# A change to a kernel

A Trainium2 kernel in raw Bass. Each change is traced through the code before it is run; then its result is given, and at the end why.

## The inputs

From the reference program:

~~~python
kernel_name = 'mk_sandwich_d1_jaxref_r4_7a4c79'
_drawn_inputs = setup_inputs
def setup_inputs(seed: int=0):
    np.random.seed(seed)
    _w = jnp.asarray
    def _L0_attn_setup():
        import jax, jax.numpy as jnp
        import numpy as np
        B, N, D = (8, 256, 256)
        H = 16
        HD = D // H
        key = jax.random.key(seed)
        ks = jax.random.split(key, 5)
        s = 0.02
        return {'x': jax.random.normal(ks[0], (B, N, D), dtype=jnp.float32), 'w_attn': jax.random.normal(ks[1], (D, 3 * D), dtype=jnp.float32) * s, 'b_attn': jnp.zeros((3 * D,), dtype=jnp.float32), 'w_proj': jax.random.normal(ks[2], (D, D), dtype=jnp.float32) * s, 'b_proj': jnp.zeros((D,), dtype=jnp.float32)}
    _L0_attn_in = _L0_attn_setup()
    def _L0_ffn_setup():
        import jax, jax.numpy as jnp
        import numpy as np
        D_IN, D_HID = (256, 1024)
        def _ternary(key, shape):
            return jax.random.randint(key, shape, -1, 2).astype(jnp.float32)
        def _tlin(x, w, s):
            return jnp.einsum('bsi,oi->bso', x, w) * s
        key = jax.random.key(seed)
        ks = jax.random.split(key, 12)
        inv = lambda fan: 1.0 / np.sqrt(fan).astype(np.float32)
        return {'x': jax.random.normal(ks[0], (4, 512, D_IN), dtype=jnp.float32), 'w1_w': _ternary(ks[1], (D_HID, D_IN)), 'w1_s': jax.random.uniform(ks[2], (D_HID,), dtype=jnp.float32) * inv(D_IN), 'w2_w': _ternary(ks[3], (D_HID, D_IN)), 'w2_s': jax.random.uniform(ks[4], (D_HID,), dtype=jnp.float32) * inv(D_IN), 'h1_w': _ternary(ks[5], (D_HID, D_HID)), 'h1_s': jax.random.uniform(ks[6], (D_HID,), dtype=jnp.float32) * inv(D_HID), 'h2_w': _ternary(ks[7], (D_HID, D_HID)), 'h2_s': jax.random.uniform(ks[8], (D_HID,), dtype=jnp.float32) * inv(D_HID), 'w3_w': _ternary(ks[9], (D_IN, D_HID)), 'w3_s': jax.random.uniform(ks[10], (D_IN,), dtype=jnp.float32) * inv(D_HID)}
    _L0_ffn_in = _L0_ffn_setup()
    _d = {'L0_attn_x': _L0_attn_in['x'], 'L0_attn_w_attn': _L0_attn_in['w_attn'], 'L0_attn_b_attn': _L0_attn_in['b_attn'], 'L0_attn_w_proj': _L0_attn_in['w_proj'], 'L0_attn_b_proj': _L0_attn_in['b_proj'], 'L0_ffn_w1_w': _L0_ffn_in['w1_w'], 'L0_ffn_w1_s': _L0_ffn_in['w1_s'], 'L0_ffn_w2_w': _L0_ffn_in['w2_w'], 'L0_ffn_w2_s': _L0_ffn_in['w2_s'], 'L0_ffn_h1_w': _L0_ffn_in['h1_w'], 'L0_ffn_h1_s': _L0_ffn_in['h1_s'], 'L0_ffn_h2_w': _L0_ffn_in['h2_w'], 'L0_ffn_h2_s': _L0_ffn_in['h2_s'], 'L0_ffn_w3_w': _L0_ffn_in['w3_w'], 'L0_ffn_w3_s': _L0_ffn_in['w3_s']}
    _x0 = _d['L0_attn_x']
    _d['L0_attn_x'] = jax.random.normal(jax.random.fold_in(jax.random.key(seed), 1), (1, 4096, 256), dtype=_x0.dtype)
    del _x0
    return _d
def setup_inputs(seed=0):
    import zlib
    import numpy as np
    out = dict(_drawn_inputs(seed))
    spreads = {'L0_attn_b_attn': (0.0, 0.1), 'L0_attn_b_proj': (0.0, 0.1)}
    factors = {}
    for name, (base, spread) in spreads.items():
        noise = np.random.default_rng([zlib.crc32(name.encode()), seed]).standard_normal(out[name].shape)
        drawn = base * np.exp(spread * noise) if base else spread * noise
        out[name] = jnp.asarray(drawn.astype(out[name].dtype))
    for name, factor in factors.items():
        out[name] = (out[name] * factor).astype(out[name].dtype)
    return out
~~~

## The kernel

This version passes the check below. Parts that the changes do not touch are left out, as marked.

~~~python
from contextlib import ExitStack
import concourse.bass as bass
from concourse import mybir
F32 = mybir.dt.float32
BF = mybir.dt.bfloat16
FR = mybir.dt.float32r
I32 = mybir.dt.int32
ALU = mybir.AluOpType
ACT = mybir.ActivationFunctionType
AX = mybir.AxisListType
T = 4096
D = 256
H = 16
HD = 16
F = 1024
CW = 512
NC = T // CW
GH = 4
NG = H // GH
SLOTS = 4
PBN = 8
LSTEP = 3
# ... lines 23 to 52 stand in the diff
        self.e = e
        self.seen = {}
    def wait_ge(self, sem, value):
        if self.seen.get(sem.name, 0) < value:
            self.e.wait_ge(sem, value)
            self.seen[sem.name] = value
def row_max_times():
    clock = [0.0]
    for u, (g, c) in enumerate(UNITS):
        for kt in range(LENGTH[u]):
# ... lines 63 to 69 left out
    due = []
# ... lines 71 to 73 left out
        low = to_clock(max(BEGIN[NC - 1] - MARGIN, BEGIN[u - 3] + 2))
# ... lines 75 to 78 left out
    due = [to_step(v) for v in due[::-1]]
    for i in range(1, len(due)):
# ... lines 81 to 92 stand in the diff
    def advance(upto):
        nonlocal chunk, called, queued, at
        said = ""
        t = min(at, upto)
# ... lines 97 to 102 stand in the diff
                called += 1
                if called == CHUNK_CALLS + (0 if chunk else AHEAD_CALLS):
                    chunk, called = chunk + 1, 0
            while queued < len(due) and due[queued] < t:
                said += "p"
                queued += 1
            if t >= upto:
                break
            t = min(t + 0.1, upto)
        at = t
        turns.append(said)
    step = 0
    for u in range(NU):
        if u and NC <= u + SLOTS - 1 < NU:
            unloaded.append(u + SLOTS - 1)
        for kt in range(LENGTH[u]):
            loads.append([])
# ... lines 120 to 155 stand in the diff
    h2hi = nc.dram_tensor("h2_hi", (F, F), F32, kind="Internal").ap()
    lows = {n: nc.dram_tensor(f"low_{n}", shape, F32, kind="Internal").ap()
# ... lines 158 to 160 left out
    with ctx:
        def sb(name, shape, dt=F32):
            return ctx.enter_context(nc.sbuf_tensor(name, shape, dt))
        def sem(name):
            return ctx.enter_context(nc.semaphore(name))
        base = -(-nc.sbuf_base // 32) * 32
        sb("area", [128, 18432 + 16384 + 8192 + 8704])
        def at(name, first, n, dt=F32):
# ... lines 169 to 176 stand in the diff
        wst = at("wst", A0 + 14336 + 3072, 1024, FR)
        h2r = at("h2r", A1, 8192, FR)
# ... lines 179 to 184 left out
        accs = sb("accs", [128, 1])
        one = sb("one", [128, 1])
        flag = sb("flag", [1, 1])
# ... lines 188 to 194 stand in the diff
        stats = sb("stats", [128, 4, 6])
        mv = sb("mv", [128, 4, 2])
# ... lines 197 to 222 stand in the diff
        H1 = wres[:, 4096:12288].rearrange("p (k n) -> p k n", k=8)
        W3 = wres[:, 12288:14336].rearrange("p (k n) -> p k n", k=8)
        H2 = h2r[:, :].rearrange("p (k n) -> p k n", k=8)
        WP = tail[:, 0:512].rearrange("p (k n) -> p k n", k=2)
# ... lines 227 to 235 left out
        XX = [late3[:, 1024 * b:1024 + 1024 * b].rearrange("p (i d) -> p i d", i=4)
              for b in range(2)]
        YY = late3[:, 2048:3072].rearrange("p (i d) -> p i d", i=4)
        OT = late3[:, 3072:4096].rearrange("p (k t) -> p k t", k=2)
        ZZ = late3[:, 3072:4096].rearrange("p (i d) -> p i d", i=4)
        BP = late3[:, 4096:4352]
# ... lines 242 to 246 left out
        HA = [har[:, 4096 * i:4096 * i + 4096].rearrange("p (k t) -> p k t", k=8) for i in range(2)]
        HB = [hbr[:, 4096 * i:4096 * i + 4096].rearrange("p (k t) -> p k t", k=8) for i in range(2)]
        WL = wlr[:, :]
        s_id = sem("s_id")
        s_w = sem("s_w")
        s_c = sem("s_c")
        s_g = sem("s_g")
        s_ko = sem("s_ko")
# ... lines 255 to 257 left out
        s_vv = sem("s_vv")
        s_pw = sem("s_pw")
        s_xn = sem("s_xn")
# ... lines 261 to 271 stand in the diff
        s_kl = [sem(f"s_k{g}") for g in range(NG)]
        s_ql = [sem(f"s_q{s}") for s in range(SLOTS)]
        s_ap = sem("s_ap")
        s_mx = sem("s_mx")
        s_mt = sem("s_mt")
        s_ms = sem("s_ms")
        s_mw = [sem("s_mw0"), sem("s_mw1")]
        s_mr = [sem(f"s_mr{s}") for s in range(SLOTS)]
        s_sT = sem("s_sT")
        s_ex = sem("s_ex")
        s_pv = sem("s_pv")
# ... lines 283 to 293 left out
        s_fl = sem("s_fl")
# ... lines 295 to 344 left out
        bank_of = {}
        def tensor_program(e):
            w = Lane(e)
            ring_free = [(s_c, 4)] * len(MXB)
            taken = 0
            def take(what):
# ... lines 351 to 416 stand in the diff
                yield
                for i in range(4):
                    w.wait_ge(s_on, 2 * n + 2)
# ... lines 420 to 427 stand in the diff
                g, c = UNITS[u]
                off = 128 * max(0, kt - 4 * c)
                w.wait_ge(s_ex, 4 * step + 4)
                w.wait_ge(s_oc, u)
                w.wait_ge(s_ve, 4 * (kt // 4) + 4)
# ... lines 433 to 439 left out
            def beat(n):
                for kind in turns[n]:
                    next(chunks if kind == "c" else maxima)
# ... lines 443 to 450 left out
            step = 0
# ... lines 452 to 479 stand in the diff
                    step += 1
# ... lines 481 to 487 stand in the diff
                    next(early, None)
# ... lines 489 to 493 left out
            w.wait_ge(s_ex, NSC)
# ... lines 495 to 502 left out
            def take(what):
                nonlocal taken
                r = taken % 8
                taken += 1
                bank_of[what] = ps[:, r, :]
                if free8[r]:
                    w.wait_ge(*free8[r])
                return r, bank_of[what]
# ... lines 511 to 598 left out
        def vector_program(e):
# ... lines 600 to 622 left out
            def turned(c):
                X = INX[c % 2]
                w.wait_ge(s_x[c % 2], 16 * (c // 2 + 1))
                yield from norm_steps([X[:, i, :] for i in range(4)])
                yield
                for i in range(4):
                    w.wait_ge(s_pw, norms)
                    e.tensor_scalar(X[:, i, :], X[:, i, :], mv[:, i, 0:1], rstd[:, i:i + 1],
# ... lines 631 to 682 stand in the diff
                                yield
            def row_max(u, c, n):
                bank = bank_of["rows", u]
# ... lines 686 to 706 stand in the diff
                dn = DN0 if n == 0 else DN
                for k in range(2):
                    w.wait_ge(s_in[b], 32 * (n // 2 + 1))
                    w.wait_ge(s_dr[b], 256 * (n // 2 + 1))
                    e.tensor_tensor(OT[:, k, :], OT[:, k, :], dn[:, k, :],
                                    ALU.mult).then_inc(s_on, 1)
                    yield
                for i in range(4):
                    w.wait_ge(s_pj, 4 * n + i + 1)
# ... lines 716 to 722 stand in the diff
                yield from norm_steps([YY[:, i, :] for i in range(4)])
                for i in range(4):
                    w.wait_ge(s_pw, norms)
                    e.tensor_scalar(YY[:, i, :], YY[:, i, :], mv[:, i, 0:1], rstd[:, i:i + 1],
                                    ALU.subtract, ALU.mult).then_inc(s_yn, 1)
# ... lines 728 to 751 left out
            def beat(n):
                for kind in turns[n]:
                    next(chunks if kind == "c" else maxima)
            early = iter(())
# ... lines 756 to 769 stand in the diff
                        next(early, None)
            for _ in early:
                pass
            def two_parts(bank, dst, n, j, m):
                w.wait_ge(s_sp, 24 * n + j + 1)
                e.tensor_tensor(dst[1][:, m, :], bank, dst[0][:, m, :],
                                ALU.subtract).then_inc(s_sq, 1)
# ... lines 777 to 809 left out
            for n in range(NC):
# ... lines 811 to 838 left out
                for i in range(4):
                    w.wait_ge(s_l4, 4 * n + i + 1)
                    w.wait_ge(s_pj, 4 * min(n + 2, NC))
                    e.tensor_tensor(ZZ[:, i, :], bank_of["w3", n, i][:, 0:D], S3,
                                    ALU.mult).then_inc(s_z, 1)
# ... lines 844 to 846 left out
        def scalar_program(e):
            w = Lane(e)
# ... lines 849 to 860 stand in the diff
                    if kind == "qk":
# ... lines 862 to 875 stand in the diff
                if u >= 2:
                    w.wait_ge(s_os[u % 2], os_done(u - 2))
                e.copy(OB[:, u % 2, :], ps[:, OUB, :]).then_inc(s_oc, 1)
            def split():
                for n, name, src, res, kk, ks, js in split_tiles():
# ... lines 881 to 888 stand in the diff
                    e.copy(flat(HI) if res is None else res[:, ks, js],
# ... lines 890 to 900 left out
            def beat(n):
                for kind in turns[n]:
                    next(chunks if kind == "c" else maxima)
            step = 0
# ... lines 905 to 919 stand in the diff
                    if step > SPLIT_FROM and step % 2:
# ... lines 921 to 936 left out
            for n in range(NC):
# ... lines 938 to 957 left out
                for m in range(8):
                    w.wait_ge(s_mm, 32 * n + 25 + m)
                    bank = bank_of["h2", n, m]
                    e.activation(bank, bank, ACT.Gelu, scale=G2[:, m:m + 1]).then_inc(s_hc, 1)
# ... lines 962 to 964 left out
                if n + 1 < NC:
# ... lines 966 to 994 stand in the diff
                if n:
                    w.wait_ge(s_wd, 16 * n)
                    w.wait_ge(s_wa, n)
                e.tensor_tensor(flat(LO), flat(STG[n % 2]),
                                flat(HI) if res is None else res[:, ks, js],
                                ALU.subtract).then_inc(s_wb, 1)
            for n in range(NC, 4 * NC):
                root(n)
        def sync_program(e):
            w = Lane(e)
            def dma(dst, src):
                dst, src = (a.bitcast(F32) if a.dtype == FR else a for a in (dst, src))
                return e.dma_start(dst, src)
            dma(idf[:, :], ident).then_inc(s_id, 16)
            dma(wa, w_attn.rearrange("(k p) n -> p k n", p=128)).then_inc(s_w, 16)
            dma(ba[:, :], b_qk).then_inc(s_w, 16)
            dma(bv, b_attn[2 * D:3 * D].rearrange("(a n) -> a n", a=1)
# ... lines 1012 to 1053 stand in the diff
                    for _ in range(PIECES[u]):
# ... lines 1055 to 1068 stand in the diff
                w.wait_ge(s_oc, u + 1)
                for h in range(GH):
                    dma(oscr[16 * (GH * g + h):16 * (GH * g + h) + 16, c * CW:(c + 1) * CW],
                        OB[32 * h:32 * h + 16, u % 2, :]).then_inc(s_os[u % 2], 16)
# ... lines 1073 to 1081 stand in the diff
                    dma(dst, src).then_inc(s_wl, 16)
                dma(S3, w3_s.rearrange("(a n) -> a n", a=1).to_broadcast(
                    [128, D])).then_inc(s_wl, 16)
# ... lines 1085 to 1146 left out
            def beat(n):
                for kind in turns[n]:
                    next(chunks if kind == "c" else maxima)
            early = iter(())
            step = 0
            for u, (g, c) in enumerate(UNITS):
# ... lines 1153 to 1165 stand in the diff
                    if step > SPLIT_FROM and step % 2:
# ... lines 1167 to 1187 left out
            def dma(dst, src):
                dst, src = (a.bitcast(F32) if a.dtype == FR else a for a in (dst, src))
                return e.dma_start(dst, src)
# ... lines 1191 to 1318 left out
~~~

## The check

Each version is built for the chip and then run in the instruction-level simulator with its race detector on. The run must end, and the outputs must be finite and agree with the reference within bounds. A version can fail by a data race, a semaphore race, a deadlock, NaN or inf, wrong values, a read of memory that it has not written, or a refusal by the build. The simulator fills memory that was never written with NaN and refuses most reads of bytes that still belong to an earlier tile. The race detector takes semaphore waits and drains, with what follows from them, as order. Queue order serves between TensorE's matmuls and transposes, except in the row-tile case below; on another engine it does not order a compute instruction's write after an earlier compute instruction's read, whatever the distance. It also counts as data races, when nothing orders them, two engines on one PSUM bank and 32-partition quadrant, reads included; two matmuls from different row tiles of one tiling mode into one bank and quadrant; and two Pool instructions in which different Q7 cores both read or both write the same 16 partitions, the cores being counted from each operand's start partition. A wait on an engine's compute instruction covers its earlier compute instructions. Most reads of SBUF or PSUM bytes last written under another tensor's name are refused, padding included.

## Change 1, to the kernel above

~~~diff
--- before.py
+++ after.py
@@ -23,30 +23,28 @@
 ORDERS = [[0, 1, 2, 3, 4, 5, 6, 7], [6, 0, 7, 1, 5, 2, 4, 3],
           [3, 4, 2, 5, 1, 7, 0, 6], [7, 6, 5, 4, 3, 2, 1, 0]]
 RATE = 1.5
-LEAD = 5.0
+LEAD = 6.0
 LEAD_END = 9.0
-PIECE = 0.6
+PIECE = 1.2
 STB = [0, 1, 2]
-MXB = [3, 4, 5, 6]
+MXB = [3, 5]
 OUB = 7
 PAHEAD = 4
 MARGIN = 3
 NEG = -1.0e30
-LOWEST = -3.0e38
-ONES = 1.0019378662109375
 EPS = 1e-5
-KPART = [0, 0, 1, 0, 2, 1]
-QPART = [0, 1, 0, 2, 0, 1]
-ROWS = 96
+KPART = [0, 0, 1]
+QPART = [0, 1, 0]
+ROWS = 48
 UNITS = [(g, c) for g in range(NG) for c in ORDERS[g]]
 NU = len(UNITS)
 LENGTH = [4 * c + 4 for _, c in UNITS]
 BEGIN = [sum(LENGTH[:u]) for u in range(NU + 1)]
 STEPS = BEGIN[NU]
-PIECES = [4 * GH * (c + 1) for _, c in UNITS]
+PIECES = [2 * GH * (c + 1) for _, c in UNITS]
 PBEGIN = [sum(PIECES[:u]) for u in range(NU + 1)]
 ORDER = list(range(NC - 1, -1, -1))
-AHEAD_CALLS, CHUNK_CALLS = 14, 23
+AHEAD_CALLS, CHUNK_CALLS = 13, 7
 SPLIT_FROM = 84
 class Lane:
     def __init__(self, e):
@@ -81,12 +79,11 @@
         due[i] = max(due[i], due[i - 1])
     for u in range(NC - 1, -1, -1):
         n = LENGTH[u]
-        due = [BEGIN[u] - n - MARGIN + i / 4 for i in range(4 * n)] + due
+        due = [BEGIN[u] - n - MARGIN + i / 2 for i in range(2 * n)] + due
     return due
 def beats():
     due = row_max_times()
     ends = [-15, -10] + [2 * c * c - 2 * c - 7 - PAHEAD for c in range(2, NC)]
-    per = 60
     chunk = called = queued = 0
     at = -40
     turns, loads, unloaded = [], [], []
@@ -97,6 +94,7 @@
         while True:
             while chunk < NC:
                 first = ends[chunk - 1] if chunk else -40
+                per = 16 if chunk else 24
                 if called >= per * (t - first) / (ends[chunk] - first) and t < ends[chunk]:
                     break
                 said += "c"
@@ -120,36 +118,28 @@
             while unloaded and chunk == NC:
                 loads[step].append(unloaded.pop(0))
             advance(step)
-            for h in range(GH):
-                advance(step + (h + 1) / 4)
+            for p in range(2):
+                advance(step + (p + 1) / 2)
             step += 1
     return turns, loads
 def stages():
-    for n in range(8):
-        if n < 4:
-            yield "qk", n
-        if n in (4, 6):
-            yield "v", n - 4
-        if 1 <= n < 5:
-            yield "first", n - 1
-        if 2 <= n < 6:
-            yield "rest", n - 2
-        if 3 <= n < 7:
-            yield "second", n - 3
-        if 4 <= n < 8:
-            yield "third", n - 4
+    for n in range(4):
+        yield "qk", n
+    yield "v", 0
+    yield "v", 2
 def inputs(turned, projected):
     yield from turned(0)
     for c in range(NC):
         ahead = turned(c + 1) if c + 1 < NC else iter(())
         for _ in projected(c):
             yield
-            next(ahead, None)
+            for _ in range(3):
+                next(ahead, None)
         yield
 def build(nc, x, w_attn, b_attn, b_qk, w_proj, b_proj, w1t, w1_s, w2t, w2_s, h1t, h1_s, h2t, h2_s,
           w3t, w3_s, ident, out):
-    scr = nc.dram_tensor("qk_parts", (3, 2 * D, T), BF, kind="Internal").ap()
-    mscr = nc.dram_tensor("row_max", (NG * NC, 3, GH * CW), BF, kind="Internal").ap()
+    scr = nc.dram_tensor("qk_parts", (2, 2 * D, T), F32, kind="Internal").ap()
+    mscr = nc.dram_tensor("row_max", (NG * NC, 2, GH * CW), F32, kind="Internal").ap()
     oscr = nc.dram_tensor("attn_out", (D, T), F32, kind="Internal").ap()
     dscr = nc.dram_tensor("attn_den", (NC, H, CW), F32, kind="Internal").ap()
     rscr = nc.dram_tensor("attn_rec", (NC, H, CW), F32, kind="Internal").ap()
@@ -169,8 +159,9 @@
             return nc.alloc_sbuf_tensor_at(name, [128, n], dt, offset=base + 4 * first)
         A0, A1, A2, A3 = 0, 18432, 18432 + 16384, 18432 + 16384 + 8192
         r4 = at("r4", A0, 18432)
-        r1 = at("r1", A1, 16384)
-        r2 = at("r2", A2, 8192)
+        ks = at("ks", A1, 16384, FR)
+        qs = at("qs", A2, 4096, FR)
+        pb = at("pb", A2 + 4096, 4096)
         V = at("V", A3, 8704)[:, :].rearrange("p (t h d) -> p t h d", t=T // 128, h=H)
         wres = at("wres", A0, 14336, FR)
         tail = at("tail", A0 + 14336, 3072)
@@ -188,7 +179,7 @@
         idf = sb("idf", [128, 128])
         idb = sb("idb", [128, 128], BF)
         mask_k = sb("mask_k", [128, 128], BF)
-        mask_q = sb("mask_q", [128, 512], BF)
+        mask_q = sb("mask_q", [128, 128], BF)
         wa = r4[:, 14336:15872].rearrange("p (k n) -> p k n", k=2)
         ba = sb("ba", [128, 4])
         bv = r4[:, 15872:16128]
@@ -197,26 +188,23 @@
         ve = sb("ve", [128, 4])
         rstd = sb("rstd", [128, 4])
         half = sb("half", [128, 4])
-        mp = sb("mp", [128, 2, 16, NC])
+        mp = sb("mp", [128, 2, GH, 4, NC])
         mm = sb("mm", [128, 16])
-        m1 = sb("m1", [16, 3, 128], BF)
-        mr = sb("mr", [16, 128])
+        m1 = sb("m1", [16, 2, 128], FR)
         ps = ctx.enter_context(nc.psum_tensor("ps", [128, 8, 512], F32))
-        KS = r1[:, :].bitcast(BF).rearrange("p (b h t) -> p b h t", b=2, h=GH)
-        QS = r2[:, 0:4096].bitcast(BF).rearrange("p (s h t) -> p s h t", s=SLOTS, h=GH)
-        PB = r2[:, 4096:8192].rearrange("p (n t) -> p n t", n=PBN)
+        KS = ks[:, :].rearrange("p (b h t) -> p b h t", b=2, h=2)
+        QS = qs[:, :].rearrange("p (s h t) -> p s h t", s=SLOTS, h=2)
+        PB = pb[:, :].rearrange("p (n t) -> p n t", n=PBN)
         def cut(b):
-            v = r4[:, 7168 * b:7168 * b + 7168]
+            v = r4[:, 7168 * b:7168 * b + 2048]
             return (v[:, 0:1024].rearrange("p (i d) -> p i d", i=4),
                     v[:, 1024:2048].rearrange("p (k t) -> p k t", k=2),
-                    v[:, 2048:4096].rearrange("p (f t) -> p f t", f=4),
-                    [v[:, 4096 + 1024 * i:5120 + 1024 * i].bitcast(BF)
-                     .rearrange("p (f t) -> p f t", f=4) for i in range(3)])
+                    at(f"parts{b}", A0 + 7168 * b + 2048, 4096, FR)[:, :].rearrange(
+                        "p (i f t) -> p i f t", i=2, f=4))
         bufs = [cut(0), cut(1)]
         INX = [b[0] for b in bufs]
         INT = [b[1] for b in bufs]
-        T0 = [b[2] for b in bufs]
-        TP = [b[3] for b in bufs]
+        TP = [b[2] for b in bufs]
         OB = tail[:, 2048:3072].rearrange("p (b t) -> p b t", b=2)
         W1 = wres[:, 0:2048].rearrange("p (k n) -> p k n", k=2)
         W2 = wres[:, 2048:4096].rearrange("p (k n) -> p k n", k=2)
@@ -261,11 +249,8 @@
         s_tr = sem("s_tr")
         s_xt = sem("s_xt")
         s_qk = sem("s_qk")
-        s_t0 = sem("s_t0")
-        s_p1 = sem("s_p1")
-        s_p2 = sem("s_p2")
-        s_p3 = sem("s_p3")
-        s_p4 = sem("s_p4")
+        s_hi = sem("s_hi")
+        s_lo = sem("s_lo")
         s_v = sem("s_v")
         s_ve = sem("s_ve")
         s_scr = [sem("s_scr0"), sem("s_scr1")]
@@ -351,66 +336,75 @@
                 nonlocal taken
                 r = taken % len(MXB)
                 taken += 1
-                bank_of[what] = ps[:, MXB[r], :]
+                bank_of[what] = ps[:, MXB[r]:MXB[r] + 2, :]
                 w.wait_ge(*ring_free[r])
                 return r, bank_of[what]
             def turned(c):
                 for _ in range(12):
                     yield
+                w.wait_ge(s_id, 16)
+                w.wait_ge(s_xn, 4 * c + 4)
+                r, bank = take(("turn", c))
                 for k in range(2):
-                    w.wait_ge(s_id, 16)
-                    w.wait_ge(s_xn, 4 * c + 4)
-                    r, bank = take(("turn", c, k))
                     for i in range(4):
-                        e.transpose(bank[:, 128 * i:128 * i + 128],
-                                    INX[c % 2][:, i, 128 * k:128 * k + 128],
-                                    idf[:, :]).then_inc(s_tr, 1)
-                    ring_free[r] = (s_xt, 2 * c + k + 1)
-                    yield
+                        mm_ = e.transpose(bank[:, k, 128 * i:128 * i + 128],
+                                          INX[c % 2][:, i, 128 * k:128 * k + 128], idf[:, :])
+                mm_.then_inc(s_tr, 1)
+                ring_free[r] = (s_xt, c + 1)
+                yield
             def projected(c):
                 for kind, f in stages():
                     if kind == "qk":
-                        w.wait_ge(s_xt, 2 * c + 2)
+                        w.wait_ge(s_xt, c + 1)
                         w.wait_ge(s_w, 48)
                         r, bank = take(("qk", c, f))
+                        ring_free[r] = (s_hi, 4 * c + f + 1)
                         for k in range(2):
-                            mm_ = e.matmul(bank, wa[:, k, 128 * f:128 * f + 128],
+                            mm_ = e.matmul(bank[:, 0, :], wa[:, k, 128 * f:128 * f + 128],
                                            INT[c % 2][:, k, :], start=(k == 0), stop=(k == 1))
                         mm_.then_inc(s_qk, 1)
-                        ring_free[r] = (s_t0, 4 * c + f + 1)
                     if kind == "v":
                         r, bank = take(("v", c, f))
+                        ring_free[r] = (s_ve, 4 * c + f + 2)
                         for i in (f, f + 1):
-                            o = bank[:, 256 * (i % 2):256 * (i % 2) + 256]
                             for k in range(2):
-                                mm_ = e.matmul(o, INT[c % 2][:, k, 128 * i:128 * i + 128],
+                                mm_ = e.matmul(bank[:, i % 2, 0:D], INT[c % 2][:, k, 128 * i:128 * i + 128],
                                                wa[:, k, 2 * D:3 * D], start=(k == 0),
                                                stop=(k == 1))
                             mm_.then_inc(s_v, 1)
-                        ring_free[r] = (s_ve, 4 * c + f + 2)
                     yield
             def pieces():
                 n = 0
                 for u, (g, c) in enumerate(UNITS):
-                    for h in range(GH):
+                    for p in range(2):
                         for qt in range(4):
                             for k in range(c + 1):
                                 wide = CW if k < c else 128 * (qt + 1)
                                 w.wait_ge(s_ql[u % SLOTS], 96 * (u // SLOTS + 1))
                                 w.wait_ge(s_kl[g], 96 * (k + 1))
                                 r, bank = take(("piece", n))
-                                e.matmul(bank[:, 0:wide],
-                                         QS[0:ROWS, u % SLOTS, h, 128 * qt:128 * qt + 128],
-                                         KS[0:ROWS, g % 2, h, CW * k:CW * k + wide], start=True,
-                                         stop=True).then_inc(s_ap, 1)
+                                for j in range(2):
+                                    rows = slice(64 * j, 64 * j + ROWS)
+                                    mm_ = e.matmul(
+                                        bank[:, j, 0:wide],
+                                        QS[rows, u % SLOTS, p, 128 * qt:128 * qt + 128],
+                                        KS[rows, g % 2, p, CW * k:CW * k + wide], start=True,
+                                        stop=k < c, tile_position=(64 * j, 0))
+                                if k == c:
+                                    w.wait_ge(s_c, 3)
+                                    w.wait_ge(s_g, 2)
+                                    for j in range(2):
+                                        mm_ = e.matmul(bank[:, j, wide - 128:wide], idb[:, :],
+                                                       mask_q[:, :], start=False, stop=True)
+                                mm_.then_inc(s_ap, 1)
                                 n += 1
                                 ring_free[r] = (s_mx, n)
                                 if n == PBEGIN[u + 1]:
                                     r, bank = take(("rows", u))
-                                    w.wait_ge(s_ms, 5 * u + 1)
-                                    e.transpose(bank[0:16, 0:128], mm[:, :],
+                                    w.wait_ge(s_ms, 3 * u + 1)
+                                    e.transpose(bank[0:16, 0, 0:128], mm[:, :],
                                                 idf[:, :]).then_inc(s_mt, 1)
-                                    ring_free[r] = (s_ms, 5 * u + 3)
+                                    ring_free[r] = (s_ms, 3 * u + 3)
                                 yield
             def front_a(n, take):
                 yield
@@ -420,8 +414,8 @@
                     w.wait_ge(s_wl, 96)
                     r, bank = take(("proj", n, i))
                     for k in range(2):
-                        mm_ = e.matmul(bank[:, 0:D], OT[:, k, 128 * i:128 * i + 128], WP[:, k, :],
-                                       start=(k == 0), stop=(k == 1))
+                        mm_ = e.matmul(bank[:, 0, 0:D], OT[:, k, 128 * i:128 * i + 128],
+                                       WP[:, k, :], start=(k == 0), stop=(k == 1))
                     mm_.then_inc(s_pj, 1)
                     yield r, (s_y, 4 * n + i + 1)
             def values(step, u, kt):
@@ -452,28 +446,30 @@
             late = None
             for u, (g, c) in enumerate(UNITS):
                 for kt in range(LENGTH[u]):
-                    beat(5 * step)
+                    beat(3 * step)
                     off = 128 * max(0, kt - 4 * c)
-                    for h in range(GH):
-                        n = 4 * step + h
-                        bank = ps[:, STB[n % len(STB)], :]
-                        w.wait_ge(s_ex, n + 1 - len(STB)) if n >= len(STB) else None
-                        w.wait_ge(s_mr[u % SLOTS], 16 * (u // SLOTS + 1))
+                    for p in range(2):
+                        w.wait_ge(s_mr[u % SLOTS], 32 * (u // SLOTS + 1))
                         w.wait_ge(s_ql[u % SLOTS], 96 * (u // SLOTS + 1))
                         w.wait_ge(s_kl[g], 96 * (kt // 4 + 1))
-                        w.wait_ge(s_g, 6)
-                        if g % 2:
-                            w.wait_ge(s_ko, 1)
-                        mm_ = e.matmul(bank[:, off:CW],
-                                       KS[0:ROWS + 3, g % 2, h, 128 * kt:128 * kt + 128],
-                                       QS[0:ROWS + 3, u % SLOTS, h, off:CW], start=True,
-                                       stop=kt < 4 * c)
+                        n = 4 * step + 2 * p
+                        for j in range(2):
+                            rows = slice(64 * j, 64 * j + ROWS + 2)
+                            if n + j >= len(STB):
+                                w.wait_ge(s_ex, n + j + 1 - len(STB))
+                            mm_ = e.matmul(ps[:, STB[(n + j) % len(STB)], off:CW],
+                                           KS[rows, g % 2, p, 128 * kt:128 * kt + 128],
+                                           QS[rows, u % SLOTS, p, off:CW], start=True,
+                                           stop=kt < 4 * c, tile_position=(64 * j, 0))
+                            if kt < 4 * c:
+                                mm_.then_inc(s_sT, 1)
                         if kt >= 4 * c:
                             w.wait_ge(s_c, 3)
-                            mm_ = e.matmul(bank[:, off:off + 128], idb[:, :], mask_k[:, :],
-                                           start=False, stop=True)
-                        mm_.then_inc(s_sT, 1)
-                        beat(5 * step + h + 1)
+                            w.wait_ge(s_g, 4)
+                            for j in range(2):
+                                e.matmul(ps[:, STB[(n + j) % len(STB)], off:off + 128], idb[:, :],
+                                         mask_k[:, :], start=False, stop=True).then_inc(s_sT, 1)
+                        beat(3 * step + p + 1)
                     if late is not None:
                         values(*late)
                     late = (step, u, kt)
@@ -481,7 +477,7 @@
                     if u == NU - 4 and kt == 0:
                         w.wait_ge(s_fl, 1)
                         r, bank = take("flag")
-                        e.matmul(bank[0:1, 0:1], accs[:, :], one[:, :], start=True,
+                        e.matmul(bank[0:1, 0, 0:1], accs[:, :], one[:, :], start=True,
                                  stop=True).then_inc(s_fl, 1)
                         ring_free[r] = (s_fl, 3)
                         early = early_front()
@@ -631,52 +627,30 @@
                                     ALU.subtract, ALU.mult).then_inc(s_xn, 1)
                     yield
                 yield
-                yield
             def projected(c):
                 b = c % 2
                 for kind, f in stages():
                     if kind == "v":
                         for i in (f, f + 1):
-                            w.wait_ge(s_v, 4 * c + f + 2)
+                            w.wait_ge(s_v, 4 * c + i + 1)
                             w.wait_ge(s_w, 48)
-                            w.wait_ge(s_g, 6)
+                            w.wait_ge(s_g, 7)
                             e.tensor_tensor(
                                 V[:, 4 * c + i, :, 0:HD],
-                                bank_of["v", c, f][:, 256 * (i % 2):256 * (i % 2) + 256].rearrange(
-                                    "p (h d) -> p h d", h=H),
+                                bank_of["v", c, f][:, i % 2, 0:D].rearrange("p (h d) -> p h d", h=H),
                                 bv.rearrange("p (h d) -> p h d", h=H), ALU.add).then_inc(s_ve, 1)
-                    if kind == "rest":
-                        w.wait_ge(s_p1, 4 * c + f + 1)
-                        e.tensor_tensor(T0[b][:, f, :], T0[b][:, f, :], TP[b][0][:, f, :],
-                                        ALU.subtract).then_inc(s_p2, 1)
-                    if kind == "second":
-                        w.wait_ge(s_p2, 4 * c + f + 1)
-                        e.tensor_copy(TP[b][1][:, f, :], T0[b][:, f, :]).then_inc(s_p3, 1)
-                    if kind == "third":
-                        w.wait_ge(s_p3, 4 * c + f + 1)
-                        e.tensor_tensor(TP[b][2][:, f, :], T0[b][:, f, :], TP[b][1][:, f, :],
-                                        ALU.subtract).then_inc(s_p4, 1)
                     yield
             def pieces():
                 n = 0
                 for u, (g, c) in enumerate(UNITS):
-                    for h in range(GH):
+                    for p in range(2):
                         for qt in range(4):
                             for k in range(c + 1):
                                 wide = CW if k < c else 128 * (qt + 1)
-                                bank = bank_of["piece", n]
-                                dst = mp[:, u % 2, 4 * h + qt, k:k + 1]
                                 w.wait_ge(s_ap, n + 1)
-                                if k < c:
-                                    e.tensor_reduce(dst, bank[:, 0:wide], AX.X,
-                                                    ALU.max).then_inc(s_mx, 1)
-                                else:
-                                    w.wait_ge(s_g, 2)
-                                    if n:
-                                        w.wait_ge(s_mx, n)
-                                    e.tensor_tensor_reduce(
-                                        bank[:, 0:wide], bank[:, 0:wide], mask_q[:, 512 - wide:512],
-                                        1.0, LOWEST, ALU.add, ALU.max, dst).then_inc(s_mx, 1)
+                                e.tensor_reduce(mp[:, u % 2, 2 * p:2 * p + 2, qt, k],
+                                                bank_of["piece", n][:, :, 0:wide], AX.X,
+                                                ALU.max).then_inc(s_mx, 1)
                                 n += 1
                                 if n == PBEGIN[u + 1]:
                                     row_max(u, c, n)
@@ -686,21 +660,17 @@
                 w.wait_ge(s_mx, n)
                 if u:
                     w.wait_ge(s_mt, u)
-                e.tensor_reduce(mm[:, :], mp[:, u % 2, :, 0:c + 1], AX.X, ALU.max).then_inc(s_ms, 1)
+                e.tensor_reduce(mm[:, :], mp[:, u % 2, :, :, 0:c + 1], AX.X,
+                                ALU.max).then_inc(s_ms, 1)
                 w.wait_ge(s_mt, u + 1)
                 if u:
                     w.wait_ge(s_mw[(u - 1) % 2], 16 * ((u - 1) // 2 + 1))
-                e.tensor_scalar(m1[:, 0, :], bank[0:16, 0:128], -1.0, None,
+                e.tensor_scalar(m1[:, 0, :], bank[0:16, 0, 0:128], -1.0, None,
                                 ALU.mult).then_inc(s_ms, 1)
-                w.wait_ge(s_ms, 5 * u + 2)
-                e.scalar_tensor_tensor(out=mr[:, :], in0=bank[0:16, 0:128], scalar=-1.0,
-                                       in1=m1[:, 0, :], op0=ALU.mult,
+                w.wait_ge(s_ms, 3 * u + 2)
+                e.scalar_tensor_tensor(out=m1[:, 1, :], in0=bank[0:16, 0, 0:128], scalar=-1.0,
+                                       in1=m1[:, 0, :].bitcast(F32), op0=ALU.mult,
                                        op1=ALU.subtract).then_inc(s_ms, 1)
-                w.wait_ge(s_ms, 5 * u + 3)
-                e.tensor_copy(m1[:, 1, :], mr[:, :]).then_inc(s_ms, 1)
-                w.wait_ge(s_ms, 5 * u + 4)
-                e.tensor_tensor(m1[:, 2, :], mr[:, :], m1[:, 1, :],
-                                ALU.subtract).then_inc(s_ms, 1)
             def front_a(n):
                 b = n % 2
                 X = XX[b]
@@ -716,7 +686,8 @@
                     w.wait_ge(s_bp, 16)
                     if n:
                         w.wait_ge(s_t3, 2 * n)
-                    e.tensor_tensor(YY[:, i, :], bank_of["proj", n, i][:, 0:D], BP,
+                    bank = bank_of["proj", n, i]
+                    e.tensor_tensor(YY[:, i, :], bank[:, 0, 0:D] if n == 0 else bank[:, 0:D], BP,
                                     ALU.add).then_inc(s_y, 1)
                     yield
                 w.wait_ge(s_y, 4 * n + 4)
@@ -756,14 +727,14 @@
             step = 0
             for u in range(NU):
                 for kt in range(LENGTH[u]):
-                    for j in range(5):
-                        beat(5 * step + j)
+                    for j in range(3):
+                        beat(3 * step + j)
                     step += 1
                     if u == NU - 4 and kt == 0:
                         w.wait_ge(s_wa, NS)
                         e.tensor_reduce(accs[:, :], acc[:, :], AX.X, ALU.add).then_inc(s_fl, 1)
                         w.wait_ge(s_fl, 2)
-                        e.tensor_copy(flag[:, :], bank_of["flag"][0:1, 0:1]).then_inc(s_fl, 1)
+                        e.tensor_copy(flag[:, :], bank_of["flag"][0:1, 0, 0:1]).then_inc(s_fl, 1)
                         early = early_front()
                     next(early, None)
                     if u > NU - 4:
@@ -849,12 +820,11 @@
             def turned(c):
                 for _ in range(12):
                     yield
-                for k in range(2):
-                    w.wait_ge(s_tr, 8 * c + 4 * k + 4)
-                    if c >= 2:
-                        w.wait_ge(s_v, 4 * (c - 2) + 4)
-                    e.copy(INT[c % 2][:, k, :], bank_of["turn", c, k]).then_inc(s_xt, 1)
-                    yield
+                w.wait_ge(s_tr, c + 1)
+                if c >= 2:
+                    w.wait_ge(s_v, 4 * (c - 2) + 4)
+                e.copy(INT[c % 2], bank_of["turn", c]).then_inc(s_xt, 1)
+                yield
             def projected(c):
                 b = c % 2
                 for kind, f in stages():
@@ -862,14 +832,12 @@
                         w.wait_ge(s_qk, 4 * c + f + 1)
                         w.wait_ge(s_w, 48)
                         if c >= 2:
-                            w.wait_ge(s_p4, 4 * (c - 2) + 4)
-                        e.activation(T0[b][:, f, :], bank_of["qk", c, f], ACT.Identity,
-                                     bias=ba[:, f:f + 1]).then_inc(s_t0, 1)
-                    if kind == "first":
-                        w.wait_ge(s_t0, 4 * c + f + 1)
-                        if c >= 2:
-                            w.wait_ge(s_scr[b], 48 * (c // 2))
-                        e.copy(TP[b][0][:, f, :], T0[b][:, f, :]).then_inc(s_p1, 1)
+                            w.wait_ge(s_scr[b], 32 * (c // 2))
+                        bank = bank_of["qk", c, f][:, 0, :]
+                        e.activation(TP[b][:, 1, f, :].bitcast(F32), bank, ACT.Identity,
+                                     bias=ba[:, f:f + 1])
+                        e.activation(TP[b][:, 0, f, :], bank, ACT.Identity,
+                                     bias=ba[:, f:f + 1]).then_inc(s_hi, 1)
                     yield
             def flush(u, steps):
                 w.wait_ge(s_pv, steps)
@@ -881,8 +849,8 @@
                     flat = lambda a: a.rearrange("p (k n) -> p k n", k=kk)
                     yield
                     w.wait_ge(s_wx[n % 2], 16 * (n // 2 + 1))
-                    w.wait_ge(s_scr[0], 192)
-                    w.wait_ge(s_scr[1], 192)
+                    w.wait_ge(s_scr[0], 128)
+                    w.wait_ge(s_scr[1], 128)
                     w.wait_ge(s_v, 32)
                     if res is None and n > H2_TILES[0]:
                         w.wait_ge(s_we, 16 * (n - H2_TILES[0]))
@@ -905,15 +873,16 @@
             for u, (g, c) in enumerate(UNITS):
                 for kt in range(LENGTH[u]):
                     off = 128 * max(0, kt - 4 * c)
-                    beat(5 * step)
-                    for h in range(GH):
-                        n = 4 * step + h
-                        w.wait_ge(s_sT, n + 1)
-                        if step >= 2:
-                            w.wait_ge(s_pv, step - 1)
-                        e.activation(PB[:, n % PBN, off:CW], ps[:, STB[n % len(STB)], off:CW],
-                                     ACT.Exp, scale=HD ** -0.5).then_inc(s_ex, 1)
-                        beat(5 * step + h + 1)
+                    beat(3 * step)
+                    for p in range(2):
+                        for h in (2 * p, 2 * p + 1):
+                            n = 4 * step + h
+                            w.wait_ge(s_sT, n + 1)
+                            if step >= 2:
+                                w.wait_ge(s_pv, step - 1)
+                            e.activation(PB[:, n % PBN, off:CW], ps[:, STB[n % len(STB)], off:CW],
+                                         ACT.Exp, scale=HD ** -0.5).then_inc(s_ex, 1)
+                        beat(3 * step + p + 1)
                     if kt == 0 and u:
                         flush(u - 1, step)
                     step += 1
@@ -966,29 +935,53 @@
                     front_b(n + 1)
         def gpsimd_program(e):
             w = Lane(e)
+            def root(n):
+                w.wait_ge(s_vv, n + 1)
+                e.tensor_tensor(rstd[:, :], ve[:, :], half[:, :], ALU.pow).then_inc(s_pw, 1)
             e.memset(mask_q[:, :], 0.0).then_inc(s_g, 1)
             w.wait_ge(s_g, 1)
-            e.affine_select(out=mask_q[:, 384:512], in_=mask_q[:, 384:512], compare_op=ALU.is_ge,
-                            fill=NEG, base=0, pattern=[[-1, 128]],
-                            channel_multiplier=1).then_inc(s_g, 1)
-            w.wait_ge(s_g, 2)
+            e.affine_select(out=mask_q[:, :], in_=mask_q[:, :], compare_op=ALU.is_ge, fill=NEG,
+                            base=0, pattern=[[-1, 128]], channel_multiplier=1).then_inc(s_g, 1)
             e.memset(mask_k[:, :], 0.0).then_inc(s_g, 1)
             w.wait_ge(s_g, 3)
             e.affine_select(out=mask_k[:, :], in_=mask_k[:, :], compare_op=ALU.is_ge, fill=NEG,
                             base=0, pattern=[[1, 128]], channel_multiplier=-1).then_inc(s_g, 1)
-            w.wait_ge(s_g, 4)
-            e.memset(r1[ROWS:ROWS + 3, 0:8192], ONES).then_inc(s_g, 1)
-            w.wait_ge(s_g, 5)
+            for n, rows in enumerate((slice(32, 64), slice(96, 128))):
+                w.wait_ge(s_g, 4 + n)
+                e.memset(KS[rows, 0, :, 0:CW].bitcast(F32), 1.0).then_inc(s_g, 1)
+            w.wait_ge(s_g, 6)
             e.memset(V[:, :, :, HD:HD + 1], 1.0).then_inc(s_g, 1)
-            w.wait_ge(s_g, 6)
-            e.memset(r1[ROWS:ROWS + 3, 8192:16384], ONES).then_inc(s_ko, 1)
-            w.wait_ge(s_ko, 1)
             w.wait_ge(s_c, 1)
-            def root(n):
-                w.wait_ge(s_vv, n + 1)
-                e.tensor_tensor(rstd[:, :], ve[:, :], half[:, :], ALU.pow).then_inc(s_pw, 1)
-            for n in range(NC):
-                root(n)
+            w.wait_ge(s_g, 7)
+            def turned(c):
+                for _ in range(6):
+                    yield
+                root(c)
+                w.wait_ge(s_pw, c + 1)
+                if c == 0:
+                    for n, rows in enumerate((slice(32, 64), slice(96, 128))):
+                        w.wait_ge(s_g, 7 + n)
+                        e.memset(KS[rows, 0, :, CW:T].bitcast(F32), 1.0).then_inc(s_g, 1)
+                    w.wait_ge(s_g, 9)
+                if c == 1:
+                    for n, rows in enumerate((slice(32, 64), slice(96, 128))):
+                        if n:
+                            w.wait_ge(s_ko, n)
+                        e.memset(KS[rows, 1, :, :].bitcast(F32), 1.0).then_inc(s_ko, 1)
+                    w.wait_ge(s_ko, 2)
+            def projected(c):
+                for kind, f in stages():
+                    if kind == "qk":
+                        w.wait_ge(s_hi, 4 * c + f + 1)
+                        if c or f:
+                            w.wait_ge(s_lo, 4 * c + f)
+                        low = TP[c % 2][:, 1, f, :]
+                        e.tensor_tensor(low, low.bitcast(F32), TP[c % 2][:, 0, f, :].bitcast(F32),
+                                        ALU.subtract).then_inc(s_lo, 1)
+                    yield
+            for _ in inputs(turned, projected):
+                pass
+            w.wait_ge(s_lo, 4 * NC)
             for n, name, src, res, kk, ks, js in split_tiles():
                 flat = lambda a: a.rearrange("p (k n) -> p k n", k=kk)
                 w.wait_ge(s_wh, n + 1)
@@ -1012,42 +1005,52 @@
                 .to_broadcast([128, D])).then_inc(s_w, 16)
             def load_x(c):
                 if c >= 2:
-                    w.wait_ge(s_tr, 8 * (c - 2) + 8)
+                    w.wait_ge(s_tr, c - 1)
                 dma(INX[c % 2], x[c * CW:(c + 1) * CW, :].rearrange(
                     "(i p) d -> p i d", p=128)).then_inc(s_x[c % 2], 16)
             def load_k(g, c):
-                w.wait_ge(s_scr[c % 2], 48 * (c // 2 + 1))
+                w.wait_ge(s_scr[c % 2], 32 * (c // 2 + 1))
+                if g == 0:
+                    w.wait_ge(s_g, 9 if c else 6)
+                if g == 1:
+                    w.wait_ge(s_ko, 2)
                 if g >= 2:
                     w.wait_ge(s_sT, st_done(NC * (g - 1) - 1))
-                for i in range(6):
-                    dma(KS[16 * i:16 * i + 16, g % 2, :, c * CW:(c + 1) * CW],
-                        scr[KPART[i], D + 64 * g:D + 64 * g + 64, c * CW:(c + 1) * CW].rearrange(
-                            "(h d) t -> d h t", d=HD)).then_inc(s_kl[g], 16)
+                for j in range(2):
+                    for i in range(3):
+                        first = 64 * j + 16 * i
+                        dma(KS[first:first + 16, g % 2, :, c * CW:(c + 1) * CW],
+                            scr[KPART[i], D + 64 * g:D + 64 * g + 64, c * CW:(c + 1) * CW]
+                            .rearrange("(h j d) t -> j d h t", j=2, d=HD)[j]).then_inc(s_kl[g], 16)
             def load_q(u):
                 g, c = UNITS[u]
-                w.wait_ge(s_scr[c % 2], 48 * (c // 2 + 1))
+                w.wait_ge(s_scr[c % 2], 32 * (c // 2 + 1))
                 if u >= SLOTS:
                     w.wait_ge(s_sT, st_done(u - SLOTS))
-                for i in range(6):
-                    dma(QS[16 * i:16 * i + 16, u % SLOTS, :, :],
-                        scr[QPART[i], 64 * g:64 * g + 64, c * CW:(c + 1) * CW].rearrange(
-                            "(h d) t -> d h t", d=HD)).then_inc(s_ql[u % SLOTS], 16)
+                for j in range(2):
+                    for i in range(3):
+                        first = 64 * j + 16 * i
+                        dma(QS[first:first + 16, u % SLOTS, :, :],
+                            scr[QPART[i], 64 * g:64 * g + 64, c * CW:(c + 1) * CW].rearrange(
+                                "(h j d) t -> j d h t", j=2, d=HD)[j]).then_inc(
+                                    s_ql[u % SLOTS], 16)
             def turned(c):
                 for _ in range(13):
                     yield
-                yield
                 if c + 2 < NC:
                     load_x(c + 2)
             def projected(c):
                 for kind, f in stages():
                     yield
-                w.wait_ge(s_p4, 4 * c + 4)
-                for i in range(3):
+                w.wait_ge(s_lo, 4 * c + 4)
+                for i in range(2):
                     dma(scr[i].rearrange("(f p) t -> p f t", p=128)[:, :, c * CW:(c + 1) * CW],
-                        TP[c % 2][i]).then_inc(s_scr[c % 2], 16)
+                        TP[c % 2][:, i, :, :]).then_inc(s_scr[c % 2], 16)
                 load_k(0, c)
                 load_q(c)
-                load_k(1, c)
+                for n in range(c - 2, c + 1 if c == NC - 1 else c - 1):
+                    if n >= 0:
+                        load_k(1, n)
             def pieces():
                 n = 0
                 for u, (g, c) in enumerate(UNITS):
@@ -1055,14 +1058,16 @@
                         n += 1
                         if n == PBEGIN[u + 1]:
                             s = u % SLOTS
-                            w.wait_ge(s_ms, 5 * u + 5)
+                            w.wait_ge(s_ms, 3 * u + 3)
                             dma(mscr[u].rearrange("i (p q) -> p i q", q=128),
                                 m1[:, :, :]).then_inc(s_mw[u % 2], 16)
                             w.wait_ge(s_mw[u % 2], 16 * (u // 2 + 1))
                             if u >= SLOTS:
                                 w.wait_ge(s_sT, st_done(u - SLOTS))
-                            dma(QS[ROWS:ROWS + 3, s, :, :].rearrange("i h t -> i (h t)"),
-                                mscr[u]).then_inc(s_mr[s], 16)
+                            for j in range(2):
+                                dma(QS[64 * j + ROWS:64 * j + ROWS + 2, s, :, :],
+                                    mscr[u].rearrange("i (h j t) -> j i h t", j=2, t=CW)[j]
+                                    ).then_inc(s_mr[s], 16)
                         yield
             def flush(u):
                 g, c = UNITS[u]
@@ -1073,9 +1078,9 @@
                     dma(dscr[c, GH * g + h:GH * g + h + 1, :],
                         OB[32 * h + 16:32 * h + 17, u % 2, :]).then_inc(s_os[u % 2], 16)
             def split():
-                w.wait_ge(s_scr[0], 192)
-                w.wait_ge(s_scr[1], 192)
-                w.wait_ge(s_tr, 64)
+                w.wait_ge(s_scr[0], 128)
+                w.wait_ge(s_scr[1], 128)
+                w.wait_ge(s_tr, 8)
                 w.wait_ge(s_v, 32)
                 dma(WP, w_proj.rearrange("(k p) n -> p k n", p=128)).then_inc(s_wl, 16)
                 for dst, src in ((S1, w1_s), (S2, w2_s), (G1, h1_s), (G2, h2_s)):
@@ -1153,13 +1158,13 @@
                 for kt in range(LENGTH[u]):
                     for q in q_loads[step]:
                         load_q(q)
-                    beat(5 * step)
+                    beat(3 * step)
                     ahead = u // NC + 1
                     k = step - BEGIN[NC * (ahead - 1)]
                     if 2 <= ahead < NG and k % 8 == 0 and k < 8 * NC:
                         load_k(ahead, k // 8)
-                    for j in range(1, 5):
-                        beat(5 * step + j)
+                    for j in range(1, 3):
+                        beat(3 * step + j)
                     if kt == 0 and u:
                         flush(u - 1)
                     step += 1
~~~

### Trace

1. The diff, hunk by hunk.
- Constants: `MXB = [3, 5]`, `KPART`/`QPART` of three entries, `ROWS = 48`, halved `PIECES`, `AHEAD_CALLS, CHUNK_CALLS = 13, 7`.
- `beats`, `stages`, `inputs`: new pacing, six stages, and three `next(ahead, None)` per stage.
- DRAM: `scr` and `mscr` become two F32 parts.
- SBUF: `ks`, `qs`, `pb`, `parts{b}`, smaller `mask_q`, reshaped `mp`, `m1` as FR.
- Semaphores: `s_hi`, `s_lo` replace `s_t0`, `s_p1` to `s_p4`.
- Tensor: `take` returns two banks; row-tiled pieces and scores; mask matmuls; `front_a` writes `bank[:, 0, 0:D]`; the flag matmul changes likewise.
- Vector: pair reductions, three `s_ms` per unit, a conditional in `front_a`.
- Scalar: two activations per qk tile. Gpsimd: ones, roots, low parts. Sync: split loads, new counts.

2. Do the call counts agree? Tensor `turned` yields 12 + 1 = 13, scalar 13, sync 13. `projected` yields 6, plus one closing yield: 7. Chunk 0 takes 13 + 7 = 20, which is `CHUNK_CALLS + AHEAD_CALLS`. Ahead calls number 18, enough for sync's 14th call, which runs `load_x(c + 2)`. Pieces are 2·4·(c+1) = 8(c+1) = `PIECES`; `due` gets `range(2 * n)` with n = 4c+4, the same number. `per` is local to `advance` and set before use. The later `due` entries are in omitted lines.

3. Space. `ks` 16384 and `qs` + `pb` 8192 words fill the areas of `r1` and `r2`. `parts1` ends at 7168 + 6144 = 13312, below `wa` at 14336. Growth is small: `m1` and `mp` grow little, while `mask_q` shrinks and `mr` goes.

4. Low parts. Scalar writes F32 to `TP[b][:, 1, f]` and rounded values to `TP[b][:, 0, f]`; only the second increments `s_hi`, and a wait on it covers the first. Gpsimd waits `s_hi >= 4c+f+1`, subtracts in place, increments `s_lo`. Sync waits `s_lo >= 4c+4` and stores two DMAs, 32 on `s_scr`. Chunk 2 waits 32 before rewriting; the last wait is 4·32 = 128. This closes.

5. Ones rows. `s_g` runs 1, 2, 3, 4 for the masks, 5 and 6 for the first columns, 7 for V, 8 and 9 for the rest. `load_k(0, 0)` waits 6, later chunks wait 9, group 1 waits `s_ko` 2. Partitions 32 to 47 are overwritten by K afterwards; 48, 49, 112, 113 keep 1.0. Pool memsets starting at partition 32 map cores differently from operands starting at 0: is an earlier `low` instruction unordered with them? After `low` f=2 of chunk 0 comes `root(1)` and `w.wait_ge(s_pw, c + 1)`, which covers earlier Pool instructions. Waits follow each memset too. Closed.

6. Row tiles. In a piece, j=0 writes bank 3 or 5 and j=1 writes 4 or 6, so the two tiles never share a bank. The diagonal mask matmul uses all 128 rows, another tiling mode, and accumulates on columns whose bits the start matmul set. Scores rotate three banks: n+j = 0 and 3 share bank 0 from different row tiles. Before 3, tensor waits `s_ex >= 1`; that exp waited `s_sT >= 1`. Ordered. On a diagonal step both masks of p=0 are issued before p=1 needs their exps, so no cycle.

7. Row maxima. `s_ms` takes three values per unit: tensor waits 3u+1, vector 3u+2, sync 3u+3, and the ring slot is freed at 3u+3. `m1` is rewritten after `s_mw` of u-1. `mscr` order is (h, qt, q), matching "i (h j t) -> j i h t"; two loads give 32, the count scores wait for. `mm` as [128, 16] against a reduced [4, 4] has the right element count; whether the builder demands equal ranks is not printed. The V banks are split per i, with `s_v` 4c+i+1, so vector and tensor use different banks.

8. K loads of group 1. Sync issues n = 0 at c=2, through n = 4 at c=6, then 5, 6, 7 at c=7: all eight. Each gives 96 on `s_kl[1]`. Their `s_scr` waits are already met by then.

9. `front_a` on TensorE. The first `take` sets `bank_of[what] = ps[:, MXB[r]:MXB[r] + 2, :]`, three dimensions. The second, unchanged `take` after the attention loop sets `bank_of[what] = ps[:, r, :]`, two dimensions [128, 512], and returns it. The changed function takes `take` as an argument and then writes `bank[:, 0, 0:D]` for every n. Question: can it be run with the second `take`?

10. Vector's changed line is `bank[:, 0, 0:D] if n == 0 else bank[:, 0:D]`, so projections for n ≥ 1 are expected in two-dimensional banks, the second allocator's form. Vector waits `s_pj >= 4 * n + i + 1` per chunk, and the FFN waits `4 * min(n + 2, NC)`, so `s_pj` reaches 32. Its only printed increment is in `front_a(n, take)`, which is parameterised by both n and the allocator and yields `r` with its release condition. The call for n ≥ 1 lies in omitted lines; printed lines show no other maker of those banks.

11. For n = 1, i = 0 the second `take` returns a [128, 512] view, and `bank[:, 0, 0:D]` applies three indices to two dimensions. That indexing cannot be formed, and it occurs while the tensor program is being built. The old `bank[:, 0:D]` suited both allocators. The flag matmul and vector's flag copy use only the ring `take`, so those are sound.

12. Weighing. The synchronisation of the new low parts, ones and row tiles closes on the named waits. The mismatch in step 11 does not depend on schedule and precedes any simulation. The remaining doubt is the omitted call site. Forecast: the build stops on the projection operand for the second chunk.

Verdict before the run: the build refuses it (chance of passing: 22 in 100).

### Result

The version passed the check. It also gave the right result on a Trainium2 chip.

## Why change 1 passed

A near version failed with a data race:

~~~text
RaceCondition: Serialization hazard (Pool instruction with Q7 core 2 writing SBUF partitions 32-47 then Pool instruction with Q7 core 0 writing SBUF partitions 32-47): the earlier instruction is Pool instruction #9 and engine Pool is only synchronized with Pool instructions through #8 when the current instruction issues; two Q7 cores both reading, or both writing, the same 16 SBUF partitions at the same time can corrupt data and hang the Pool engine (seen on trn2 hardware). Make the Pool engine wait for the earlier instruction's completion before it issues the current one.
Earlier instruction:
[cut]
~~~

From that version to this one (the hunks that bear on the fault; 8 others are left out):

~~~diff
--- before.py
+++ after.py
@@ -957,16 +947,40 @@
             e.affine_select(out=mask_k[:, :], in_=mask_k[:, :], compare_op=ALU.is_ge, fill=NEG,
                             base=0, pattern=[[1, 128]], channel_multiplier=-1).then_inc(s_g, 1)
-            for rows in (slice(32, 64), slice(96, 128)):
+            for n, rows in enumerate((slice(32, 64), slice(96, 128))):
+                w.wait_ge(s_g, 4 + n)
                 e.memset(KS[rows, 0, :, 0:CW].bitcast(F32), 1.0).then_inc(s_g, 1)
+            w.wait_ge(s_g, 6)
             e.memset(V[:, :, :, HD:HD + 1], 1.0).then_inc(s_g, 1)
             w.wait_ge(s_c, 1)
-            root(0)
-            for rows in (slice(32, 64), slice(96, 128)):
-                e.memset(KS[rows, 0, :, CW:T].bitcast(F32), 1.0).then_inc(s_g, 1)
-            root(1)
-            for rows in (slice(32, 64), slice(96, 128)):
-                e.memset(KS[rows, 1, :, :].bitcast(F32), 1.0).then_inc(s_ko, 1)
-            for n in range(2, NC):
-                root(n)
+            w.wait_ge(s_g, 7)
+            def turned(c):
+                for _ in range(6):
+                    yield
+                root(c)
+                w.wait_ge(s_pw, c + 1)
+                if c == 0:
+                    for n, rows in enumerate((slice(32, 64), slice(96, 128))):
+                        w.wait_ge(s_g, 7 + n)
+                        e.memset(KS[rows, 0, :, CW:T].bitcast(F32), 1.0).then_inc(s_g, 1)
+                    w.wait_ge(s_g, 9)
+                if c == 1:
+                    for n, rows in enumerate((slice(32, 64), slice(96, 128))):
+                        if n:
+                            w.wait_ge(s_ko, n)
+                        e.memset(KS[rows, 1, :, :].bitcast(F32), 1.0).then_inc(s_ko, 1)
+                    w.wait_ge(s_ko, 2)
+            def projected(c):
+                for kind, f in stages():
+                    if kind == "qk":
+                        w.wait_ge(s_hi, 4 * c + f + 1)
+                        if c or f:
+                            w.wait_ge(s_lo, 4 * c + f)
+                        low = TP[c % 2][:, 1, f, :]
+                        e.tensor_tensor(low, low.bitcast(F32), TP[c % 2][:, 0, f, :].bitcast(F32),
+                                        ALU.subtract).then_inc(s_lo, 1)
+                    yield
+            for _ in inputs(turned, projected):
+                pass
+            w.wait_ge(s_lo, 4 * NC)
             for n, name, src, res, kk, ks, js in split_tiles():
                 flat = lambda a: a.rearrange("p (k n) -> p k n", k=kk)
~~~

The change adds Pool memsets whose operands start at partition 32 or 96 among Pool instructions starting at 0. The check counts Q7 cores from each operand's start, so partitions 32-47 belong to core 2 in one kind and to core 0 in the other. The GPSIMD page says consecutive Pool instructions do not synchronise the cores.

The near version waited for `s_g` 3, issued the `mask_k` `affine_select`, then issued `KS[rows, 0, :, 0:CW]` with no further wait. That likely is the message's pair: core 2 writing 32-47, then core 0 writing 32-47, with Pool synchronised only through the instruction before the earlier one. The message does not name the operands.

Here `w.wait_ge(s_g, 4 + n)` gives 4 before the first memset, after that select, and 5 before the second. Waits for 6 and 7 enclose the V memset. Later, `w.wait_ge(s_pw, c + 1)` covers `root(c)` and every earlier Pool instruction before the next memsets. Waits for `s_g` 9 and `s_ko` 2 precede the start-0 subtractions that follow those memsets. The near version's `root(0)` and `root(1)` were likewise followed by memsets without such a wait. The simulator and a chip run both passed.

The trace in hindsight. Steps 10 to 12 went wrong; step 9 reads the printed lines correctly and only asks the question. From `bank[:, 0, 0:D]` and the second allocator's `ps[:, r, :]`, step 10 inferred that tensor `front_a` builds every projection for n ≥ 1 with that allocator. No printed line makes that call, as step 10 itself says; step 11 then took it as made, and step 12 forecast from it.

The printed vector line `bank[:, 0, 0:D] if n == 0 else bank[:, 0:D]` separates the two bank forms at n == 0, which fits a tensor `front_a` called for n == 0 alone, since its printed body has no such condition. The clean build shows that no two-dimensional bank reaches the three-index expression, so the passing version does not have this fault.

Step 5 found the real hazard and closed the `low` instructions and `root(1)` correctly. It never tested the first crossing, from the `mask_k` select to the first KS memset, which `w.wait_ge(s_g, 4 + n)` orders; "Waits follow each memset too" covers only the other direction. The counts in steps 2, 4 and 8 hold, and so do the offsets in step 3. Step 3 is wrong that `mp` grows: 2·16·8 and 2·4·4·8 are both 256 words per partition, so only its shape changes.

To carry over. When Pool instructions with operands starting at partition 32 or 96 are mixed with ones starting at 0, check for a completion wait at every crossing, in both directions. A build fault that needs a particular call should not be forecast with confidence from printed lines that never show that call.
